# A change to a kernel

A Trainium2 kernel in raw Bass. Each change is traced through the code before it is run; then its result is given, and at the end why.

## The inputs

From the reference program:

~~~python
kernel_name = 'mk_gnn_preln_d1_gnn_r8_3109e3'
_drawn_inputs = setup_inputs
def setup_inputs(seed: int=0):
    np.random.seed(seed)
    _w = jnp.asarray
    def _rec_inputs():
        import jax
        import jax.numpy as jnp
        _gk = jax.random.key(seed)
        x = -0.0003713 + 1 * jax.random.normal(jax.random.fold_in(_gk, 1), (6250, 256), jnp.float32)
        _s = jax.random.randint(jax.random.fold_in(_gk, 2), (100000,), 0, 6250, jnp.int32)
        _d = jax.random.randint(jax.random.fold_in(_gk, 3), (100000,), 0, 6250, jnp.int32)
        _loop = jnp.arange(6250, dtype=jnp.int32)
        src = jnp.concatenate([_s, _d, _loop])
        dst = jnp.concatenate([_d, _s, _loop])
        _o = jnp.argsort(dst, stable=True)
        src = src[_o]
        dst = dst[_o]
        edge_attr_65 = 0.000166551 + 1.00014 * jax.random.normal(jax.random.fold_in(_gk, 11), (206250, 65), jnp.float32)
        return (x, src, dst, edge_attr_65)
    x, src, dst, edge_attr_65 = _rec_inputs()
    def _L0_gnn_setup():
        import jax, jax.numpy as jnp
        import numpy as np
        N_NODES = 6250
        N_EDGES = 100000
        D = 256
        F_EDGE = 64
        LN_EPS = 1e-05
        key = jax.random.key(seed)
        ks = jax.random.split(key, 12)
        s = 0.05
        return {'x': jax.random.normal(ks[0], (N_NODES, D), jnp.float32), 'edge_index': jax.random.randint(ks[1], (2, N_EDGES), 0, N_NODES, jnp.int64), 'edge_attr': jax.random.normal(ks[2], (N_EDGES, F_EDGE + 1), jnp.float32), 'W_e1': jax.random.normal(ks[3], (D, F_EDGE), jnp.float32) * s, 'b_e1': jnp.zeros((D,), jnp.float32), 'W_e2': jax.random.normal(ks[4], (D, D), jnp.float32) * s, 'b_e2': jnp.zeros((D,), jnp.float32), 'W_le': jax.random.normal(ks[5], (D, D), jnp.float32) * s, 'b_le': jnp.zeros((D,), jnp.float32), 'W_g1': jax.random.normal(ks[6], (D, D), jnp.float32) * s, 'b_g1': jnp.zeros((D,), jnp.float32), 'ln_g': jnp.ones((D,), jnp.float32), 'ln_b': jnp.zeros((D,), jnp.float32), 'W_g2': jax.random.normal(ks[7], (D, D), jnp.float32) * s, 'b_g2': jnp.zeros((D,), jnp.float32)}
    _L0_gnn_all = _L0_gnn_setup()
    _L0_gnn_in = {k: v for k, v in _L0_gnn_all.items() if k in ('W_e1', 'b_e1', 'W_e2', 'b_e2', 'W_le', 'b_le', 'W_g1', 'b_g1', 'ln_g', 'ln_b', 'W_g2', 'b_g2')}
    del _L0_gnn_all
    return {'x': x, 'src': src, 'dst': dst, 'edge_attr_65': edge_attr_65, 'L0_gnn_W_e1': _L0_gnn_in['W_e1'], 'L0_gnn_b_e1': _L0_gnn_in['b_e1'], 'L0_gnn_W_e2': _L0_gnn_in['W_e2'], 'L0_gnn_b_e2': _L0_gnn_in['b_e2'], 'L0_gnn_W_le': _L0_gnn_in['W_le'], 'L0_gnn_b_le': _L0_gnn_in['b_le'], 'L0_gnn_W_g1': _L0_gnn_in['W_g1'], 'L0_gnn_b_g1': _L0_gnn_in['b_g1'], 'L0_gnn_ln_g': _L0_gnn_in['ln_g'], 'L0_gnn_ln_b': _L0_gnn_in['ln_b'], 'L0_gnn_W_g2': _L0_gnn_in['W_g2'], 'L0_gnn_b_g2': _L0_gnn_in['b_g2']}
def setup_inputs(seed=0):
    import zlib
    import numpy as np
    out = dict(_drawn_inputs(seed))
    spreads = {'L0_gnn_b_e1': (0.0, 2.0),
     'L0_gnn_b_e2': (0.0, 0.445),
     'L0_gnn_b_le': (0.0, 0.1),
     'L0_gnn_b_g1': (0.0, 2.0),
     'L0_gnn_ln_g': (1.0, 0.2),
     'L0_gnn_ln_b': (0.0, 0.1),
     'L0_gnn_b_g2': (0.0, 0.1)}
    factors = {'edge_attr_65': 4.079, 'L0_gnn_W_e1': 4.893}
    for name, (base, spread) in spreads.items():
        noise = np.random.default_rng([zlib.crc32(name.encode()), seed]).standard_normal(out[name].shape)
        drawn = base * np.exp(spread * noise) if base else spread * noise
        out[name] = jnp.asarray(drawn.astype(out[name].dtype))
    for name, factor in factors.items():
        out[name] = (out[name] * factor).astype(out[name].dtype)
    return out
~~~

## The kernel

This version passes the check below. Parts that the changes do not touch are left out, as marked.

~~~python
import concourse.bass as bass
from concourse import mybir
from contextlib import ExitStack
F32 = mybir.dt.float32
F32R = mybir.dt.float32r
I32 = mybir.dt.int32
ALU = mybir.AluOpType
ACT = mybir.ActivationFunctionType
AX = mybir.AxisListType
N = 6250
E = 206250
D = 256
F = 64
EPS = 1e-05
P = 128
NT = 49
NP = NT * P
LAST = N - (NT - 1) * P
ST = 125
NS = E // ST
TILES = (E + P - 1) // P
FULL = E // P
TAIL = E - FULL * P
UNITS = TILES // 4
GU = 4
GROUPS = (UNITS + GU - 1) // GU
GE = GU * 4 * P
TOP = NP - P
# ... lines 29 to 34 stand in the diff
    ctx = ExitStack()
    with ctx:
        tables = nc.dram_tensor("gather_table", [NP, D], F32, kind="Internal").ap()
        aggd = nc.dram_tensor("aggregate_table", [NP + P, D], F32, kind="Internal").ap()
        def sb(name, shape, dt=F32, c=ctx):
            return c.enter_context(nc.sbuf_tensor(name, shape, dt))
        def sem(name, c=ctx):
            return c.enter_context(nc.semaphore(name))
        bank = [ctx.enter_context(nc.psum_tensor(f"bank{i}", [P, 512], F32)) for i in range(8)]
        ident = sb("ident", [P, P])
        ones = sb("ones", [P, P])
        iota = sb("iota", [P, P])
# ... lines 47 to 49 left out
        wcr = sb("wcr", [P, 2, 2, D], F32R)
        c2r = sb("c2r", [P, D], F32R)
        g1r = sb("g1r", [P, D], F32R)
        onr = sb("onr", [P, P], F32R)
        sidx = sb("sidx", [P, TILES], I32)
        slot = sb("slot", [P, TILES])
        gt = sb("gt", [P, TILES])
        base = sb("base", [P, GROUPS])
        base_i = sb("base_i", [1, GROUPS], I32)
        flag_i = sb("flag_i", [1, 1], I32)
        b1 = sb("b1", [P, 2])
        wc = sb("wc", [P, 2, D])
        c2 = sb("c2", [1, D])
# ... lines 63 to 66 left out
        wgr = sb("wgr", [P, 4, 2, D], F32R)
# ... lines 68 to 70 left out
        def setup(c):
            we2 = sb("we2", [P, 2, D], F32, c)
            wle = sb("wle", [P, 2, D], F32, c)
            wg1 = sb("wg1", [P, 2, D], F32, c)
            wg2 = sb("wg2", [P, 2, D], F32, c)
            btmp = sb("btmp", [P, D], F32, c)
            btmr = sb("btmr", [P, D], F32R, c)
            bg1 = sb("bg1", [1, D], F32, c)
            be2 = sb("be2", [P, 2], F32, c)
            iota_i = sb("iota_i", [P, P], I32, c)
            dst_i = sb("dst_i", [P, TILES], I32, c)
            first_i = sb("first_i", [P, GROUPS], I32, c)
            low2 = sb("low2", [P, 4], F32, c)
# ... lines 84 to 89 stand in the diff
            s_c = sem("s_c", c)
            s_v = sem("s_v", c)
            s_bad = sem("s_bad", c)
            s_f = sem("s_f", c)
            loads = [
                (w1[0:F, :], W_e1T), (w1[F:P, :], W_e1T),
# ... lines 96 to 100 left out
                (wg1[:, :, :], W_g1T.rearrange("(k p) n -> p k n", p=P)),
                (bg1[:, :], b_g1[None, :]),
                (lng[:, :], ln_g),
                (lnb[:, :], ln_b),
                (wg2[:, :, :], W_g2T.rearrange("(k p) n -> p k n", p=P)),
                (bg2[:, :], b_g2[None, :].broadcast_to([P, D])),
            ]
            edges = [
                (dst_i[:, 0:FULL], dst_m), (dst_i[0:TAIL, FULL:TILES], dst[FULL * P:E][:, None]),
                (sidx[:, 0:FULL], src_m), (sidx[0:TAIL, FULL:TILES], src[FULL * P:E][:, None]),
# ... lines 111 to 120 stand in the diff
            def gpsimd(eng):
# ... lines 122 to 134 stand in the diff
                        eng.matmul(bank[0][:, D * k:D * k + D], we2[:, m, P * k:P * k + P], wle[:, m, :],
                                   start=(m == 0), stop=(m == 1))
                for m in range(2):
# ... lines 138 to 145 stand in the diff
                def link(ins):
# ... lines 147 to 203 stand in the diff
            s_bl = sem(f"s_bl{tag}", c)
            s_x = [sem(f"s_x{tag}_{i}", c) for i in range(G)]
            s_st = sem(f"s_st{tag}", c)
            s_ag = sem(f"s_ag{tag}", c)
            s_ep = sem(f"s_ep{tag}", c)
            s_sq = sem(f"s_sq{tag}", c)
            s_rs = sem(f"s_rs{tag}", c)
# ... lines 211 to 259 stand in the diff
                    eng.wait_ge(s_t, g + 1)
                    for k in range(2):
                        last = eng.copy(aggT[:, k, t * P:(t + n) * P], bank[4 + 2 * (g % 2) + k][:, 0:n * P])
                    last.then_inc(s_e, 1)
                def root(g):
                    t, n = NODE_GROUPS[g]
                    eng.wait_ge(s_ep, g + 1)
                    eng.activation(rs[:, t:t + n], rs[:, t:t + n], ACT.Sqrt).then_inc(s_sq, 1)
                root(0)
                for g, (t, n) in enumerate(NODE_GROUPS):
                    if g + 1 < G:
                        root(g + 1)
                    eng.wait_ge(s_n, g + 1)
                    if g >= 2:
                        eng.wait_ge(s_hb, g - 1)
                        eng.wait_ge(s_t, g - 1)
                    for j in range(n):
                        last = eng.activation(h[:, g % 2, j, :], x_sb[:, t + j, :], ACT.Relu,
                                              bias=nb[:, t + j:t + j + 1], scale=rs[:, t + j:t + j + 1])
# ... lines 279 to 284 stand in the diff
                eng.wait_ge(s_id, 1)
                eng.affine_select(out=ident[:, :], in_=ident[:, :], compare_op=ALU.not_equal, fill=1.0,
                                  base=0, pattern=[[-1, P]], channel_multiplier=1).then_inc(s_id, 1)
# ... lines 288 to 298 stand in the diff
                    eng.wait_ge(s_h, g + 1)
                    if g >= 2:
                        eng.wait_ge(s_e, g - 1)
                    for j in range(n):
                        for k in range(2):
# ... lines 304 to 311 stand in the diff
                b = nodes(c, "a")
# ... lines 313 to 337 stand in the diff
                block = c.enter_context(nc.Block())
# ... lines 339 to 362 stand in the diff
                mh = sb("mh", [P, 2, 4, D], F32R, c)
                ml = sb("ml", [P, 2, 4, D], F32R, c)
# ... lines 365 to 377 stand in the diff
                r_t = sem("r_t", c)
                r_mh = sem("r_mh", c)
# ... lines 380 to 386 left out
                LA = [bank[0], bank[1]]
                LB = [bank[2], bank[3], bank[4], bank[5]]
                SG = [bank[6], bank[7]]
# ... lines 390 to 407 stand in the diff
                        if u >= NX:
                            eng.wait_ge(r_t, 2 * (u - NX) + 2)
                        for j in range(4):
                            t = 4 * u + j
# ... lines 412 to 428 stand in the diff
                        for k in range(2):
                            eng.wait_ge(r_l1, 2 * u + k + 1)
# ... lines 431 to 438 left out
                    def onehot(u):
                        if u >= 2:
                            eng.wait_ge(r_oh, u - 1)
                        for j in range(4):
                            t = 4 * u + j
                            last = eng.activation(away[:, u % 2, j, :], iota[:, :], ACT.Abs, bias=slot[:, t:t + 1])
# ... lines 445 to 451 left out
                    def window_out(g):
                        eng.wait_ge(r_sg, min(GU * g + GU, UNITS))
# ... lines 454 to 462 stand in the diff
                    for u in range(UNITS):
                        if u + 1 < UNITS:
                            hidden_high(u + 1)
# ... lines 466 to 472 stand in the diff
                        message_high(u, 1)
                        if u % GU == 0 and u >= GU:
                            window_out(u // GU - 1)
# ... lines 476 to 486 stand in the diff
                        for k in range(2):
                            eng.wait_ge(r_hh, 2 * u + k + 1)
                            eng.scalar_tensor_tensor(out=hl[:, u % 2, k, :], in0=LA[k][:, :], scalar=0.0,
                                                     in1=hh[:, u % 2, k, :].bitcast(F32),
                                                     op0=ALU.max, op1=ALU.subtract).then_inc(r_hl, 1)
# ... lines 492 to 502 left out
                    def message_low(u):
                        if u >= 2:
                            eng.wait_ge(r_sg, u - 1)
                        for q in range(2):
                            eng.wait_ge(r_mh, 2 * u + q + 1)
                            eng.scalar_tensor_tensor(out=ml[:, u % 2, 2 * q:2 * q + 2, :].rearrange("p j n -> p (j n)"),
                                                     in0=LB[(2 * u + q) % 4][:, :], scalar=0.0,
                                                     in1=mh[:, u % 2, 2 * q:2 * q + 2, :].rearrange("p j n -> p (j n)").bitcast(F32),
                                                     op0=ALU.max, op1=ALU.subtract).then_inc(r_ml, 1)
                    def window_add(g):
                        b0 = eng.value_load(base_i[0:1, g:g + 1], min_val=0, max_val=TOP)
                        eng.wait_ge(r_tr, g + 1)
                        if g >= 1:
                            eng.wait_ge(r_ad, g)
# ... lines 517 to 536 stand in the diff
                    if (UNITS - 1) % GU < 2:
                        window_add(GROUPS - 2)
                    window_add(GROUPS - 1)
                @block.tensor
                def _(eng):
                    def first_layer(u):
# ... lines 543 to 549 stand in the diff
                            eng.matmul(LA[k][:, :], w1r[:, 0, k * P:k * P + P], m1[:, u % NM, :], start=True, stop=False)
                            eng.matmul(LA[k][:, :], w1r[:, 1, k * P:k * P + P], m2[:, u % NM, :],
                                       start=False, stop=True).then_inc(r_l1, 1)
# ... lines 553 to 598 left out
        def general_path(tag):
            with ExitStack() as c:
                zz = sb(f"zz{tag}", [P, 2, D], F32, c)
                raw = sb(f"raw{tag}", [F, ST], F32, c)
# ... lines 603 to 628 left out
                with nc.Block() as block:
                    @block.vector
                    def _(eng):
# ... lines 632 to 635 left out
                    def _(eng):
                        eng.memset(low[:, :], 1.0).then_inc(s1, 1)
                        eng.iota(tr_i[:, :], pattern=[[0, 1]], base=NP, channel_multiplier=1).then_inc(s2, 1)
                        eng.wait_ge(s1, 1)
                        eng.affine_select(out=low[:, :], in_=low[:, :], compare_op=ALU.is_gt, fill=0.0,
                                          base=0, pattern=[[-1, P]], channel_multiplier=1)
                    @block.sync
                    def _(eng):
# ... lines 644 to 659 left out
                with nc.Fori(0, NS) as i:
                    with nc.Block() as block:
                        @block.sync
                        def _(eng):
# ... lines 664 to 666 left out
                        def _(eng):
# ... lines 668 to 671 left out
                    with nc.Block() as block:
                        @block.sync
                        def _(eng):
                            e0 = i * ST
                            eng.dma_start(raw[:, :], attrT[1:1 + F, bass.ds(e0, ST)]).then_inc(sl, 16)
# ... lines 677 to 681 left out
                        def _(eng):
# ... lines 683 to 686 left out
                            eng.indirect_dma_start(out=aggd,
                                                   out_offset=bass.IndirectOffsetOnAxis(ap=ti[:, 0:1], axis=0),
                                                   in_=ssum[:, :], in_offset=None, compute_op=ALU.add).then_inc(s_sc, 16)
                            eng.wait_ge(s_sc, 16)
                        @block.tensor
                        def _(eng):
# ... lines 693 to 699 left out
                            eng.matmul(bank[2][0:ST, 0:D], ones[0:1, 0:ST], c2[:, :], start=False, stop=True).then_inc(s_l2, 1)
                            eng.wait_ge(s_ms, 1)
                            eng.matmul(bank[3][0:ST, 0:D], eq[:, :], msr[:, :], start=True, stop=True).then_inc(s_sum, 1)
                        @block.scalar
                        def _(eng):
# ... lines 705 to 709 left out
                        def _(eng):
                            n = [0]
                            def link(ins):
                                n[0] += 1
                                ins.then_inc(s_v, 1)
                                eng.wait_ge(s_v, n[0])
# ... lines 716 to 738 left out
                with nc.Block() as block:
                    @block.sync
                    def _(eng):
# ... lines 742 to 746 left out
                    def _(eng):
# ... lines 748 to 755 left out
                    def _(eng):
# ... lines 757 to 761 left out
        def node_update():
            with ExitStack() as c:
                G = len(NODE_GROUPS)
                x_sb = sb("u_x", [P, NT, D], F32, c)
# ... lines 766 to 798 left out
                def _(eng):
# ... lines 800 to 804 left out
                    for g, (t, n) in enumerate(NODE_GROUPS):
                        eng.wait_ge(u_y, npairs(g + 1))
                        if g < G - 1:
                            eng.dma_start(out[t * P:(t + n) * P, :].rearrange("(t p) d -> p t d", p=P),
                                          x_sb[:, t:t + n, :]).then_inc(u_o, 16)
                        else:
                            eng.dma_start(out[t * P:N, :], x_sb[0:LAST, t, :]).then_inc(u_o, 16)
                    eng.wait_ge(u_o, 16 * G)
                @block.gpsimd
                def _(eng):
                    for g, (t, n) in enumerate(NODE_GROUPS):
# ... lines 816 to 818 left out
                        eng.tensor_tensor(al[:, g % 2, :, 0:n * P], aggT[:, :, t * P:(t + n) * P],
                                          ah[:, g % 2, :, 0:n * P].bitcast(F32), ALU.subtract).then_inc(u_al, 1)
                        eng.wait_ge(u_x[g], 16)
                        eng.tensor_tensor(x_sb[:, t:t + n, :], x_sb[:, t:t + n, :],
                                          bg2[:, :].rearrange("p (a d) -> p a d", a=1).broadcast_to([P, n, D]),
                                          ALU.add).then_inc(u_xb, 1)
                @block.scalar
                def _(eng):
                    def split(g):
# ... lines 828 to 830 left out
                        eng.copy(ah[:, g % 2, :, 0:n * P], aggT[:, :, t * P:(t + n) * P]).then_inc(u_ah, 1)
                    def stash(g):
                        if g >= 4:
                            eng.wait_ge(u_t, g - 3)
                        for i, (p, j, m) in enumerate(pairs(g)):
                            eng.wait_ge(u_g1, npairs(g) + i + 1)
                            eng.copy(g1[:, g % 4, j:j + m, :],
                                     bank[p % 4][:, 0:m * D].rearrange("p (j d) -> p j d", j=m)).then_inc(u_cp, 1)
# ... lines 839 to 842 left out
                    def lift(g):
# ... lines 844 to 854 left out
                        eng.copy(rh[:, g % 3, :, 0:n * P], rt[:, g % 2, :, 0:n * P]).then_inc(u_rh, 1)
# ... lines 856 to 867 left out
                def _(eng):
                    eng.memset(x_sb[96:P, NT - 1, :], 0.0).then_inc(u_z, 1)
# ... lines 870 to 876 left out
                    def moments(g):
# ... lines 878 to 883 left out
                        eng.tensor_scalar(rs[:, t:t + n], mv[:, t:t + n, 1], EPS, None, ALU.add).then_inc(u_ep, 1)
# ... lines 885 to 893 left out
                    def low(g):
                        n = NODE_GROUPS[g][1]
                        eng.wait_ge(u_rh, g + 1)
                        eng.tensor_tensor(rl[:, g % 3, :, 0:n * P], rt[:, g % 2, :, 0:n * P],
                                          rh[:, g % 3, :, 0:n * P].bitcast(F32), ALU.subtract).then_inc(u_rl, 1)
                    def finish(g):
                        t, n = NODE_GROUPS[g]
                        eng.wait_ge(u_xb, g + 1)
                        for i, (p, j, m) in enumerate(pairs(g)):
                            eng.wait_ge(u_g2, npairs(g) + i + 1)
                            eng.tensor_tensor(x_sb[:, t + j:t + j + m, :],
                                              bank[6 + p % 2][:, 0:m * D].rearrange("p (j d) -> p j d", j=m),
                                              x_sb[:, t + j:t + j + m, :], ALU.add).then_inc(u_y, 1)
# ... lines 907 to 917 left out
                def _(eng):
# ... lines 919 to 944 left out
                    def down(g):
                        eng.wait_ge(u_rl, g + 1)
                        for i, (p, j, m) in enumerate(pairs(g)):
                            if g >= 1:
                                eng.wait_ge(u_y, npairs(g - 1) + i + 1)
                            for q in range(m):
                                last = product(bank[6 + p % 2][:, q * D:q * D + D], rh[:, g % 3, :, :],
                                               rl[:, g % 3, :, :], 2, (j + q) * P, True)
                            last.then_inc(u_g2, 1)
                    for s in range(G + 5):
                        if s < G:
                            up(s)
                        if 0 <= s - 3 < G:
# ... lines 958 to 965 stand in the diff
            general_path("b")
# ... lines 967 to 974 left out
    data = [
        ("x", w["x"]), ("src", w["src"]), ("dst", w["dst"]),
        ("src_m", w["src"][:FULL * P].reshape(FULL, P).T), ("dst_m", w["dst"][:FULL * P].reshape(FULL, P).T),
        ("pol_m", w["edge_attr_65"][:FULL * P, 0].reshape(FULL, P).T), ("pol", w["edge_attr_65"][:, 0]),
        ("first", w["dst"][::GE]),
        ("attrT", _np.ascontiguousarray(w["edge_attr_65"].T)),
# ... lines 981 to 997 left out
~~~

## The check

Each version is built for the chip and then run in the instruction-level simulator with its race detector on. The run must end, and the outputs must be finite and agree with the reference within bounds. A version can fail by a data race, a semaphore race, a deadlock, NaN or inf, wrong values, a read of memory that it has not written, or a refusal by the build. The simulator fills memory that was never written with NaN and refuses most reads of bytes that still belong to an earlier tile.

## Change 1, to the kernel above

~~~diff
--- before.py
+++ after.py
@@ -29,6 +29,11 @@
 NR = 3
 NX = 4
 NM = 4
+AHEAD = 5
+FUSE = 8
+SPLIT = 9
+GATES = 4
+OWN = 5
 NODE_GROUPS = [(4 * g, min(4, NT - 4 * g)) for g in range((NT + 3) // 4)]
 def gnn(nc, x, src, dst, src_m, dst_m, pol_m, pol, first, attrT, W_e1T, b_e1, b_e1r, W_e2, b_e2, W_leT, b_le,
         W_g1T, b_g1, ln_g, ln_b, W_g2T, b_g2, out):
@@ -84,6 +89,7 @@
             bad = sb("bad", [P, 1], F32, c)
             s_w = sem("s_w", c)
             s_i = sem("s_i", c)
+            s_g = sem("s_g", c)
             s_m = sem("s_m", c)
             s_io = sem("s_io", c)
             s_z = sem("s_zp", c)
@@ -111,10 +117,10 @@
                 (gt[:, 0:FULL], pol_m), (gt[0:TAIL, FULL:TILES], pol[FULL * P:E][:, None]),
                 (first_i[:, :], first[None, :].broadcast_to([P, GROUPS])),
             ]
-            def sync(eng):
+            def weights(eng):
                 for dst_ap, src_ap in loads:
                     eng.dma_start(dst_ap, src_ap).then_inc(s_w, 16)
-            def scalar(eng):
+            def indices(eng):
                 eng.wait_ge(s_z, 3)
                 for dst_ap, src_ap in edges:
                     eng.dma_start(dst_ap, src_ap).then_inc(s_i, 16)
@@ -122,13 +128,30 @@
                 eng.memset(dst_i[:, FULL:TILES], 0).then_inc(s_z, 1)
                 eng.memset(sidx[:, FULL:TILES], 0).then_inc(s_z, 1)
                 eng.memset(gt[:, FULL:TILES], 0.0).then_inc(s_z, 1)
-                eng.memset(ones[:, :], 1.0)
-                eng.memset(onr[:, :].bitcast(F32), 1.0)
-                eng.memset(c2r[:, :].bitcast(F32), 0.0)
-                eng.memset(g1r[:, :].bitcast(F32), 0.0)
+                eng.memset(ones[:, :], 1.0).then_inc(s_m, 1)
+                eng.memset(onr[:, :].bitcast(F32), 1.0).then_inc(s_m, 1)
+                eng.memset(c2r[:, :].bitcast(F32), 0.0).then_inc(s_m, 1)
+                eng.memset(g1r[:, :].bitcast(F32), 0.0).then_inc(s_m, 1)
                 eng.memset(w1r[:, 1, :].bitcast(F32), 0.0).then_inc(s_m, 1)
                 eng.iota(iota_i[:, :], pattern=[[1, P]], base=0, channel_multiplier=0).then_inc(s_io, 1)
-            def tensor(eng):
+                eng.wait_ge(s_z, 3)
+                eng.wait_ge(s_m, 5)
+                eng.wait_ge(s_io, 1)
+                eng.memset(m2[64:P, :, :].bitcast(F32), 0.0).then_inc(r_m2, 1)
+                eng.wait_ge(r_m2, 1)
+                eng.memset(m2[64:65, :, :].bitcast(F32), 1.0).then_inc(r_m2, 1)
+                eng.wait_ge(r_m2, 2)
+                eng.memset(m2[96:97, :, :].bitcast(F32), 1.0).then_inc(r_m2, 1)
+                eng.wait_ge(r_m2, 3)
+            def gates(eng):
+                eng.wait_ge(s_i, 16 * len(edges))
+                for i, (c0, c1) in enumerate([(0, TILES // 2), (TILES // 2, TILES)]):
+                    eng.tensor_scalar(gt[:, c0:c1], gt[:, c0:c1], 0.0, 1.0, ALU.max, ALU.min).then_inc(s_g, 1)
+                    yield
+                    eng.wait_ge(s_g, i + 1)
+                    eng.tensor_scalar(gt[:, c0:c1], gt[:, c0:c1], 0.01, None, ALU.add)
+                    yield
+            def fuse(eng):
                 eng.wait_ge(s_w, 16 * len(loads))
                 for k in range(2):
                     for m in range(2):
@@ -138,8 +161,9 @@
                     last = eng.matmul(bank[1][0:1, 0:D], be2[:, m:m + 1], wle[:, m, :],
                                       start=(m == 0), stop=(m == 1))
                 last.then_inc(s_c, 1)
+            def count_bad(eng):
                 eng.wait_ge(s_bad, 1)
-                eng.wait_ge(s_m, 1)
+                eng.wait_ge(s_m, 5)
                 eng.matmul(bank[2][0:1, 0:1], bad[:, 0:1], ones[:, 0:1], start=True, stop=True).then_inc(s_f, 1)
             def vector(eng):
                 n = [0]
@@ -147,57 +171,69 @@
                     n[0] += 1
                     ins.then_inc(s_v, 1)
                     eng.wait_ge(s_v, n[0])
-                eng.wait_ge(s_io, 1)
-                eng.tensor_copy(iota[:, :], iota_i[:, :])
-                eng.memset(low2[:, :], 0.0)
-                eng.wait_ge(s_i, 16 * len(edges))
-                eng.tensor_copy(base[:, :], first_i[:, :])
-                eng.tensor_copy(slot[:, :], dst_i[:, :])
-                link(eng.tensor_scalar(gt[:, :], gt[:, :], 0.0, 1.0, ALU.max, ALU.min))
-                link(eng.tensor_scalar(gt[:, :], gt[:, :], 0.01, None, ALU.add))
-                link(eng.tensor_scalar(base[:, :], base[:, :], float(TOP), None, ALU.min))
-                eng.tensor_copy(base_i[:, :], base[0:1, :])
                 w = 4 * GU
                 m = FULL // w
                 sv = slot[:, 0:m * w].rearrange("p (g k) -> p g k", k=w)
                 bv = base[:, 0:m].rearrange("p (g k) -> p g k", k=1).broadcast_to([P, m, w])
-                eng.tensor_tensor(sv, sv, bv, ALU.subtract)
-                link(eng.tensor_scalar(slot[:, m * w:TILES], slot[:, m * w:TILES], base[:, m:m + 1], None, ALU.subtract))
+                eng.wait_ge(s_io, 1)
+                eng.tensor_copy(iota[:, :], iota_i[:, :])
+                eng.memset(low2[:, :], 0.0)
+                yield
+                eng.wait_ge(s_i, 16 * len(edges))
+                eng.tensor_copy(base[:, :], first_i[:, :])
+                link(eng.tensor_copy(slot[:, :], dst_i[:, :]))
+                link(eng.tensor_scalar(base[:, :], base[:, :], float(TOP), None, ALU.min))
+                yield
+                eng.tensor_copy(base_i[:, :], base[0:1, :])
+                eng.tensor_tensor(sv, bv, sv, ALU.subtract)
+                link(eng.tensor_scalar(slot[:, m * w:TILES], slot[:, m * w:TILES], -1.0, base[:, m:m + 1],
+                                       ALU.mult, ALU.add))
+                yield
                 eng.tensor_reduce(low2[:, 0:1], slot[:, 0:FULL], axis=AX.X, op=ALU.max)
+                yield
                 eng.tensor_reduce(low2[:, 1:2], slot[:, 0:FULL], axis=AX.X, op=ALU.min)
+                yield
                 eng.tensor_copy(low2[0:TAIL, 2:3], slot[0:TAIL, FULL:TILES])
                 link(eng.tensor_copy(low2[0:TAIL, 3:4], slot[0:TAIL, FULL:TILES]))
-                link(eng.tensor_scalar(low2[:, 0:4:2], low2[:, 0:4:2], float(P - 1), None, ALU.is_gt))
-                link(eng.tensor_scalar(low2[:, 1:4:2], low2[:, 1:4:2], 0.0, None, ALU.is_lt))
+                link(eng.tensor_scalar(low2[:, 0:4:2], low2[:, 0:4:2], 0.0, None, ALU.is_gt))
+                link(eng.tensor_scalar(low2[:, 1:4:2], low2[:, 1:4:2], float(1 - P), None, ALU.is_lt))
                 eng.tensor_reduce(bad[:, 0:1], low2[:, :], axis=AX.X, op=ALU.max).then_inc(s_bad, 1)
-                eng.tensor_scalar(slot[:, :], slot[:, :], -1.0, None, ALU.mult)
-                eng.wait_ge(s_c, 1)
-                eng.wait_ge(s_m, 1)
-                link(eng.tensor_copy(wc[:, :, :], bank[0][:, :].rearrange("p (k n) -> p k n", k=2)))
-                link(eng.tensor_copy(c2[:, :], bank[1][0:1, 0:D]))
-                eng.tensor_copy(c2r[0:1, :], c2[:, :])
+                yield
+                eng.wait_ge(s_w, 16 * len(loads))
+                eng.wait_ge(s_m, 5)
                 eng.tensor_copy(g1r[0:1, :], bg1[:, :])
                 eng.tensor_copy(wgr[:, 0, :, :], wg1[:, :, :])
-                eng.tensor_copy(wgr[:, 2, :, :], wg2[:, :, :])
-                eng.tensor_copy(wcr[:, 0, :, :], wc[:, :, :])
+                link(eng.tensor_copy(wgr[:, 2, :, :], wg2[:, :, :]))
+                yield
+                eng.tensor_tensor(g1r[32:33, :], bg1[:, :], g1r[0:1, :].bitcast(F32), ALU.subtract)
+                eng.tensor_tensor(wgr[:, 1, :, :], wg1[:, :, :], wgr[:, 0, :, :].bitcast(F32), ALU.subtract)
+                yield
+                eng.tensor_tensor(wgr[:, 3, :, :], wg2[:, :, :], wgr[:, 2, :, :].bitcast(F32), ALU.subtract)
                 eng.tensor_copy(w1r[:, 0, :], w1[:, :])
                 link(eng.tensor_copy(btmr[64:65, :], btmp[64:65, :]))
+                yield
                 link(eng.tensor_copy(btmr[96:97, :], btmp[96:97, :]))
-                eng.tensor_tensor(g1r[32:33, :], bg1[:, :], g1r[0:1, :].bitcast(F32), ALU.subtract)
-                eng.tensor_tensor(wgr[:, 1, :, :], wg1[:, :, :], wgr[:, 0, :, :].bitcast(F32), ALU.subtract)
-                eng.tensor_tensor(wgr[:, 3, :, :], wg2[:, :, :], wgr[:, 2, :, :].bitcast(F32), ALU.subtract)
-                eng.tensor_tensor(c2r[32:33, :], c2[:, :], c2r[0:1, :].bitcast(F32), ALU.subtract)
-                eng.tensor_tensor(wcr[:, 1, :, :], wc[:, :, :], wcr[:, 0, :, :].bitcast(F32), ALU.subtract)
                 eng.tensor_tensor(w1r[0:F, 1, :], w1[0:F, :], w1r[0:F, 0, :].bitcast(F32), ALU.subtract)
                 eng.tensor_copy(w1r[64:65, 1, :], btmp[64:65, :])
                 eng.tensor_tensor(w1r[96:97, 1, :], btmp[96:97, :], btmr[96:97, :].bitcast(F32), ALU.subtract)
+                yield
+                eng.wait_ge(s_c, 1)
+                link(eng.tensor_copy(wc[:, :, :], bank[0][:, :].rearrange("p (k n) -> p k n", k=2)))
+                link(eng.tensor_copy(c2[:, :], bank[1][0:1, 0:D]))
+                yield
+                eng.tensor_copy(c2r[0:1, :], c2[:, :])
+                link(eng.tensor_copy(wcr[:, 0, :, :], wc[:, :, :]))
+                eng.tensor_tensor(c2r[32:33, :], c2[:, :], c2r[0:1, :].bitcast(F32), ALU.subtract)
+                eng.tensor_tensor(wcr[:, 1, :, :], wc[:, :, :], wcr[:, 0, :, :].bitcast(F32), ALU.subtract)
+                yield
                 eng.wait_ge(s_f, 1)
                 eng.tensor_copy(flag_i[:, :], bank[2][0:1, 0:1])
-            return {"sync": sync, "scalar": scalar, "gpsimd": gpsimd, "tensor": tensor, "vector": vector}
+                yield
+            return {"weights": weights, "indices": indices, "gpsimd": gpsimd, "gates": gates, "fuse": fuse, "count_bad": count_bad,
+                    "vector": vector}
         def nodes(c, tag):
             x_sb = sb(f"x_sb{tag}", [P, NT, D], F32, c)
             h = sb(f"h{tag}", [P, 2, 4, D], F32, c)
-            hb = sb(f"hb{tag}", [P, 2, 4, D], F32, c)
             nb = sb(f"nb{tag}", [P, NT], F32, c)
             G = len(NODE_GROUPS)
             s_z = sem(f"s_z{tag}", c)
@@ -211,49 +247,50 @@
             s_n = sem(f"s_n{tag}", c)
             s_h = sem(f"s_h{tag}", c)
             s_hb = sem(f"s_hb{tag}", c)
-            s_o = [sem(f"s_o{tag}_{i}", c) for i in range(2)]
+            s_o = sem(f"s_o{tag}", c)
             s_t = sem(f"s_t{tag}", c)
             s_e = sem(f"s_e{tag}", c)
             s_id = sem(f"s_id{tag}", c)
-            def loads(eng):
+            def loads(eng, between=None):
                 for g, (t, n) in enumerate(NODE_GROUPS[:-1]):
                     eng.dma_start(x_sb[:, t:t + n, :],
                                   x[t * P:(t + n) * P, :].rearrange("(t p) d -> p t d", p=P)).then_inc(s_x[g], 16)
                     if g == 0:
                         eng.dma_start(ble[:, :], b_le[None, :].broadcast_to([P, D])).then_inc(s_bl, 16)
+                    if g == AHEAD and between is not None:
+                        between(eng)
                 eng.wait_ge(s_z, 1)
                 eng.dma_start(x_sb[0:LAST, NT - 1, :], x[(NT - 1) * P:N, :]).then_inc(s_x[-1], 16)
             def stores(eng):
                 for g, (t, n) in enumerate(NODE_GROUPS):
                     eng.wait_ge(s_hb, g + 1)
                     eng.dma_start(tables[t * P:(t + n) * P, :].rearrange("(t p) d -> p t d", p=P),
-                                  hb[:, g % 2, 0:n, :]).then_inc(s_o[g % 2], 16)
-                for i in range(2):
-                    eng.wait_ge(s_o[i], 16 * len(range(i, G, 2)))
+                                  x_sb[:, t:t + n, :]).then_inc(s_o, 16)
+                    yield g
+                eng.wait_ge(s_o, 16 * G)
             def vector(eng):
                 eng.memset(x_sb[96:P, NT - 1, :], 0.0).then_inc(s_z, 1)
-                for s in range(G + 2):
+                for s in range(G + 1):
                     if s < G:
                         t, n = NODE_GROUPS[s]
                         eng.wait_ge(s_x[s], 16)
                         for k in range(t, t + n):
                             last = eng.bn_stats(st[:, k, :], x_sb[:, k, :])
                         last.then_inc(s_st, 1)
-                    if 1 <= s <= G:
-                        t, n = NODE_GROUPS[s - 1]
-                        eng.wait_ge(s_st, s)
+                        eng.wait_ge(s_st, s + 1)
                         for k in range(t, t + n):
                             last = eng.bn_aggr(mv[:, k, :], st[:, k, :])
                         last.then_inc(s_ag, 1)
-                        eng.wait_ge(s_ag, s)
+                        eng.wait_ge(s_ag, s + 1)
                         eng.tensor_scalar(rs[:, t:t + n], mv[:, t:t + n, 1], EPS, None, ALU.add).then_inc(s_ep, 1)
-                    if s >= 2:
-                        t, n = NODE_GROUPS[s - 2]
-                        eng.wait_ge(s_sq, s - 1)
+                    if s >= 1:
+                        t, n = NODE_GROUPS[s - 1]
+                        eng.wait_ge(s_sq, s)
                         eng.reciprocal(rs[:, t:t + n], rs[:, t:t + n]).then_inc(s_rs, 1)
-                        eng.wait_ge(s_rs, s - 1)
+                        eng.wait_ge(s_rs, s)
                         eng.scalar_tensor_tensor(out=nb[:, t:t + n], in0=mv[:, t:t + n, 0], scalar=-1.0,
                                                  in1=rs[:, t:t + n], op0=ALU.mult, op1=ALU.mult).then_inc(s_n, 1)
+                    yield s
             def scalar(eng):
                 def evacuate(g):
                     t, n = NODE_GROUPS[g]
@@ -279,6 +316,7 @@
                     last.then_inc(s_h, 1)
                     if g >= 1:
                         evacuate(g - 1)
+                    yield g
                 evacuate(G - 1)
             def gpsimd(eng):
                 eng.memset(ident[:, :], 0.0).then_inc(s_id, 1)
@@ -288,11 +326,10 @@
                 eng.wait_ge(s_bl, 16)
                 for g, (t, n) in enumerate(NODE_GROUPS):
                     eng.wait_ge(s_h, g + 1)
-                    if g >= 2:
-                        eng.wait_ge(s_o[g % 2], 16 * (g // 2))
-                    eng.tensor_tensor(hb[:, g % 2, 0:n, :], h[:, g % 2, 0:n, :],
+                    eng.tensor_tensor(x_sb[:, t:t + n, :], h[:, g % 2, 0:n, :],
                                       ble[:, :].rearrange("p (a d) -> p a d", a=1).broadcast_to([P, n, D]),
                                       ALU.add).then_inc(s_hb, 1)
+                    yield g
             def tensor(eng):
                 eng.wait_ge(s_id, 2)
                 for g, (t, n) in enumerate(NODE_GROUPS):
@@ -304,8 +341,39 @@
                             last = eng.transpose(bank[4 + 2 * (g % 2) + k][:, j * P:j * P + P],
                                                  h[:, g % 2, j, k * P:k * P + P], ident[:, :])
                     last.then_inc(s_t, 1)
+                    yield g
             return {"loads": loads, "stores": stores, "vector": vector, "scalar": scalar, "gpsimd": gpsimd,
                     "tensor": tensor}
+        r_load = [sem(f"r_load{i}") for i in range(NR)]
+        r_m2 = sem("r_m2")
+        r_rh = sem("r_rh")
+        r_rl = sem("r_rl")
+        r_cp = [sem(f"r_cp{i}") for i in range(NM)]
+        r_l1 = sem("r_l1")
+        early = ExitStack()
+        raw = sb("raw", [F, NR, 1024], F32, early)
+        m1 = sb("m1", [P, NM, 512], F32R, early)
+        m2 = sb("m2", [P, NM, 512], F32R, early)
+        def part(u):
+            return raw[:, (u // 2) % NR, 512 * (u % 2):512 * (u % 2) + 512]
+        def loaded(eng, u):
+            eng.wait_ge(r_load[(u // 2) % NR], 16 * ((u // 2) // NR + 1))
+        def load_raw(eng, n):
+            w = min(1024, E - 1024 * n)
+            eng.dma_start(raw[:, n % NR, 0:w], attrT[1:1 + F, 1024 * n:1024 * n + w]).then_inc(r_load[n % NR], 16)
+        def raw_high(eng, u):
+            loaded(eng, u)
+            if u >= NM:
+                eng.wait_ge(r_l1, 2 * (u - NM) + 2)
+            eng.copy(m1[0:F, u % NM, :], part(u)).then_inc(r_rh, 1)
+        def raw_low(eng, u):
+            loaded(eng, u)
+            eng.wait_ge(r_rh, u + 1)
+            eng.tensor_tensor(m1[F:P, u % NM, :], part(u), m1[0:F, u % NM, :].bitcast(F32),
+                              ALU.subtract).then_inc(r_rl, 1)
+        def second(eng, u):
+            eng.wait_ge(r_rh, u + 1)
+            eng.dma_start(m2[0:F, u % NM, :].bitcast(F32), m1[0:F, u % NM, :].bitcast(F32)).then_inc(r_cp[u % NM], 16)
         def prepare():
             with ExitStack() as c:
                 a = setup(c)
@@ -313,25 +381,45 @@
                 block = c.enter_context(nc.Block())
                 @block.sync
                 def _(eng):
-                    b["loads"](eng)
-                    a["sync"](eng)
-                    b["stores"](eng)
+                    b["loads"](eng, a["indices"])
+                    a["weights"](eng)
+                    for n in range(NR):
+                        load_raw(eng, n)
+                    for g in b["stores"](eng):
+                        if g == SPLIT:
+                            for u in range(3):
+                                second(eng, u)
                 @block.scalar
                 def _(eng):
-                    a["scalar"](eng)
-                    b["scalar"](eng)
+                    for g in b["scalar"](eng):
+                        if g == SPLIT:
+                            for u in range(3):
+                                raw_high(eng, u)
                 @block.gpsimd
                 def _(eng):
                     a["gpsimd"](eng)
-                    b["gpsimd"](eng)
+                    gates = a["gates"](eng)
+                    for g in b["gpsimd"](eng):
+                        if g >= GATES and g % 2 == 0:
+                            next(gates, None)
+                    for _ in gates:
+                        pass
                 @block.tensor
                 def _(eng):
-                    b["tensor"](eng)
-                    a["tensor"](eng)
+                    for g in b["tensor"](eng):
+                        if g == FUSE:
+                            a["fuse"](eng)
+                    a["count_bad"](eng)
                 @block.vector
                 def _(eng):
-                    b["vector"](eng)
-                    a["vector"](eng)
+                    own = a["vector"](eng)
+                    for step in b["vector"](eng):
+                        if step >= OWN:
+                            next(own, None)
+                    for _ in own:
+                        pass
+                    for u in range(3):
+                        raw_low(eng, u)
         def nodes_again():
             with ExitStack() as c:
                 b = nodes(c, "b")
@@ -339,24 +427,26 @@
                 @block.sync
                 def _(eng):
                     b["loads"](eng)
-                    b["stores"](eng)
+                    for _ in b["stores"](eng):
+                        pass
                 @block.scalar
                 def _(eng):
-                    b["scalar"](eng)
+                    for _ in b["scalar"](eng):
+                        pass
                 @block.gpsimd
                 def _(eng):
-                    b["gpsimd"](eng)
+                    for _ in b["gpsimd"](eng):
+                        pass
                 @block.tensor
                 def _(eng):
-                    b["tensor"](eng)
+                    for _ in b["tensor"](eng):
+                        pass
                 @block.vector
                 def _(eng):
-                    b["vector"](eng)
+                    for _ in b["vector"](eng):
+                        pass
         def edge_path():
             with ExitStack() as c:
-                raw = sb("raw", [F, NR, 1024], F32, c)
-                m1 = sb("m1", [P, NM, 512], F32R, c)
-                m2 = sb("m2", [P, NM, 512], F32R, c)
                 hh = sb("hh", [P, 2, 2, 512], F32R, c)
                 hl = sb("hl", [P, 2, 2, 512], F32R, c)
                 hx = sb("hx", [P, NX, 4, D], F32, c)
@@ -365,13 +455,7 @@
                 oh = sb("oh", [P, 3, 4, P], F32R, c)
                 away = sb("away", [P, 2, 4, P], F32, c)
                 agw = sb("agw", [P, 2, D], F32, c)
-                r_load = [sem(f"r_load{i}", c) for i in range(NR)]
                 r_hx = [sem(f"r_hx{i}", c) for i in range(NX)]
-                r_m2 = sem("r_m2", c)
-                r_rh = sem("r_rh", c)
-                r_rl = sem("r_rl", c)
-                r_cp = [sem(f"r_cp{i}", c) for i in range(NM)]
-                r_l1 = sem("r_l1", c)
                 r_hh = sem("r_hh", c)
                 r_hl = sem("r_hl", c)
                 r_l2 = sem("r_l2", c)
@@ -390,18 +474,13 @@
                 block = c.enter_context(nc.Block())
                 @block.sync
                 def _(eng):
-                    def second(u):
-                        eng.wait_ge(r_rh, u + 1)
-                        eng.dma_start(m2[0:F, u % NM, :].bitcast(F32), m1[0:F, u % NM, :].bitcast(F32)).then_inc(r_cp[u % NM], 16)
-                    for n in range((UNITS + 1) // 2):
-                        if n >= NR:
-                            second(2 * (n - NR))
-                            second(2 * (n - NR) + 1)
-                            eng.wait_ge(r_rl, 2 * (n - NR) + 2)
-                        w = min(1024, E - 1024 * n)
-                        eng.dma_start(raw[:, n % NR, 0:w], attrT[1:1 + F, 1024 * n:1024 * n + w]).then_inc(r_load[n % NR], 16)
+                    for n in range(NR, (UNITS + 1) // 2):
+                        for u in range(max(3, 2 * (n - NR)), 2 * (n - NR) + 2):
+                            second(eng, u)
+                        eng.wait_ge(r_rl, 2 * (n - NR) + 2)
+                        load_raw(eng, n)
                     for u in range(2 * ((UNITS + 1) // 2 - NR), UNITS):
-                        second(u)
+                        second(eng, u)
                 @block.gpsimd
                 def _(eng):
                     for u in range(UNITS):
@@ -412,17 +491,8 @@
                             eng.indirect_dma_start(out=hx[:, u % NX, j, :], out_offset=None, in_=tables,
                                                    in_offset=bass.IndirectOffsetOnAxis(ap=sidx[:, t:t + 1], axis=0)
                                                    ).then_inc(r_hx[u % NX], 16)
-                def part(u):
-                    return raw[:, (u // 2) % NR, 512 * (u % 2):512 * (u % 2) + 512]
-                def loaded(eng, u):
-                    eng.wait_ge(r_load[(u // 2) % NR], 16 * ((u // 2) // NR + 1))
                 @block.scalar
                 def _(eng):
-                    def raw_high(u):
-                        loaded(eng, u)
-                        if u >= NM:
-                            eng.wait_ge(r_l1, 2 * (u - NM) + 2)
-                        eng.copy(m1[0:F, u % NM, :], part(u)).then_inc(r_rh, 1)
                     def hidden_high(u):
                         if u >= 2:
                             eng.wait_ge(r_l2, 2 * (u - 2) + 2)
@@ -454,9 +524,6 @@
                         if g >= 2:
                             eng.wait_ge(r_tr, g - 1)
                         eng.copy(agw[:, g % 2, :], SG[g % 2][:, 0:D]).then_inc(r_ev, 1)
-                    raw_high(0)
-                    raw_high(1)
-                    raw_high(2)
                     hidden_high(0)
                     onehot(0)
                     onehot_end(0)
@@ -466,7 +533,7 @@
                         if u >= 1:
                             onehot_end(u)
                         if u + 3 < UNITS:
-                            raw_high(u + 3)
+                            raw_high(eng, u + 3)
                         if u + 1 < UNITS:
                             onehot(u + 1)
                         message_high(u, 0)
@@ -476,11 +543,6 @@
                     window_out(GROUPS - 1)
                 @block.vector
                 def _(eng):
-                    def raw_low(u):
-                        loaded(eng, u)
-                        eng.wait_ge(r_rh, u + 1)
-                        eng.tensor_tensor(m1[F:P, u % NM, :], part(u), m1[0:F, u % NM, :].bitcast(F32),
-                                          ALU.subtract).then_inc(r_rl, 1)
                     def hidden_low(u):
                         if u >= 2:
                             eng.wait_ge(r_l2, 2 * (u - 2) + 2)
@@ -517,20 +579,13 @@
                         to = aggT[:, :, bass.ds(b0, P)]
                         eng.tensor_tensor(to, to, SG[g % 2][:, 0:2 * P].rearrange("p (k n) -> p k n", k=2),
                                           ALU.add).then_inc(r_ad, 1)
-                    eng.memset(m2[64:P, :, :].bitcast(F32), 0.0).then_inc(r_m2, 1)
-                    eng.wait_ge(r_m2, 1)
-                    eng.memset(m2[64:65, :, :].bitcast(F32), 1.0)
-                    eng.memset(m2[96:97, :, :].bitcast(F32), 1.0).then_inc(r_m2, 1)
-                    raw_low(0)
-                    raw_low(1)
-                    raw_low(2)
                     hidden_low(0)
                     for u in range(UNITS):
                         if u + 1 < UNITS:
                             hidden_low(u + 1)
                         total(u)
                         if u + 3 < UNITS:
-                            raw_low(u + 3)
+                            raw_low(eng, u + 3)
                         message_low(u)
                         if u % GU == 2 and u >= GU:
                             window_add(u // GU - 1)
@@ -543,7 +598,7 @@
                         eng.wait_ge(r_rl, u + 1)
                         eng.wait_ge(r_cp[u % NM], 16 * (u // NM + 1))
                         if u == 0:
-                            eng.wait_ge(r_m2, 2)
+                            eng.wait_ge(r_m2, 3)
                         for k in range(2):
                             if u >= 1:
                                 eng.wait_ge(r_hl, 2 * (u - 1) + k + 1)
@@ -958,8 +1013,9 @@
                             turn(s - 3)
                         if 0 <= s - 5 < G:
                             down(s - 5)
-        prepare()
-        edge_path()
+        with early:
+            prepare()
+            edge_path()
         crowded = nc.values_load(flag_i[0:1, 0:1], min_val=0, max_val=P)
         with nc.If(crowded > 0):
             nodes_again()
~~~

### Trace

1. Hunks in order.
- Constants `AHEAD=5, FUSE=8, SPLIT=9, GATES=4, OWN=5`.
- Setup: new `s_g`; `sync`/`scalar` become `weights`/`indices`. GpSimd's memsets of `ones`, `onr`, `c2r`, `g1r` and `w1r` each bump `s_m`, and it also fills `m2` rows 64..127 with `r_m2`.
- `gt` clamping moves to GpSimd `gates`. Tensor work splits into `fuse` (banks 0, 1) and `count_bad` (bank 2).
- Setup vector becomes a generator, with `slot` computed already negated.
- Nodes: `hb` goes and GpSimd writes `x_sb` in place. One `s_o` replaces two, the vector pipeline is one step shorter, and the functions become generators.
- `raw`, `m1`, `m2` and their semaphores are allocated before `prepare`. Units 0..2 of raw_high, raw_low and second, and raw loads 0..2, move into `prepare`.
- `nodes_again` drains its generators. `edge_path` starts loads at `NR`, and first_layer waits `r_m2` 3.

2. Constants: NT=49, G=13, FULL=1611, TAIL=42, TILES=1612, UNITS=403, GROUPS=101, m=100, m*w=1600.

3. Is the negated slot the same value? Formerly (dst-base)*-1; now `tensor_tensor(sv, bv, sv, subtract)` gives base-dst for columns 0..1599. `-1.0, base[:, m:m+1], mult, add` gives base-dst for 1600..1611. The integers are exact in fp32. The test was dst-base > 127 or < 0. Now columns 1 and 3 (min and copy) use `is_lt` -127, and columns 0 and 2 (max and copy) use `is_gt` 0. Rows past 42 in columns 2 and 3 hold 0 from the memset and give 0 under both tests. The values agree.

4. Same-engine order in the vector generator. `base` copy, then `link(slot copy)`: the linked later instruction on a FIFO engine covers both. `link(base min)` precedes `base_i` and the subtractions. The linked tail write covers `sv` before the reduces. `wgr[:,0]` and `g1r[0:1]` precede `link(wgr 2)`, and their residuals come after it. `w1r[:,0]` and `btmr[64:65]` precede a link; `btmr[96:97]` is linked before its subtraction. `c2r[0:1]` precedes `link(wcr 0)`, then `c2r[32:33]` reads it. `wc` and `c2` are linked. The counter `n[0]` stays on one engine, so interleaving does not disturb it.

5. Memsets against vector writes: `g1r`, `w1r` and `c2r` are memset on GpSimd, and vector now waits `s_m` 5 in the `s_w` piece before touching any. With five increments in all, 5 means every one. `ones` in `count_bad` also waits 5.

6. `gt` ownership. The tail memset is by GpSimd, `indices` waits `s_z` 3, and `gates` waits the full `s_i`. Halves are 0..805 and 806..1611. Each clamp bumps `s_g`, and the add waits `i+1`: 1, then 2. Vector no longer writes `gt`. The four pieces fall at g=4,6,8,10. The final adds have no increment, but nothing in this block reads `gt`, and the readers are in the next Block.

7. In-place `x_sb`: can GpSimd overwrite rows still being read? The write for g waits `s_h` g+1. Scalar's activation, the last reader, carries that increment, and it waited `s_n`, which vector raised after bn_stats of g. The chain covers both readers. The store waits `s_hb` g+1 and nobody rewrites the region, so `h` alone needs recycling: scalar's g>=2 waits `s_hb` g-1 and `s_t` g-1. `s_o` is awaited only at 16*13=208, the whole total, so mixed DMA increments cannot satisfy it early. `x_sb` is freed after that.

8. Vector and scalar pipeline, possible deadlock. Step 0: ep 1. Step 1: ep 2, waits sq 1 from root(0), gives n 1. Scalar g=0 runs root(1) (needs ep 2), then waits n 1, which is met. Middle: scalar g=8 runs root(9), needing ep 10 from vector step 9; step 9 then needs sq 9, which is root(8), issued at g=7. Last: scalar g=11 runs root(12) on ep 13 at step 12; step 13 waits sq 13. No cycle.

9. Inserted waits. Sync issues x loads 0..5, then `indices` waiting `s_z` 3 from GpSimd's opening memsets, which wait on nothing foreign. The last x load waits a vector memset that is vector's first instruction. Weights and raw loads follow without waits. Vector pieces at steps 5..13 wait only `s_io`, `s_i`, `s_w`, `s_m` and vector's own `s_v`; the `s_c` piece comes after the loop. Tensor's `fuse` after g=8 waits `s_w` only. `s_f` needs tensor to finish, which needs scalar and hence vector's node steps, already done. Scalar at 9 waits `r_load` from loads issued before any store. Sync at store 9 waits `r_rh` 1..3 from scalar past its own iteration 9, which needs no store. `raw_low` runs after these. No cycle appears.

10. PSUM: transposes and evacuations use banks 4..7; fuse uses 0 and 1, read after `s_c`; count uses 2, read after `s_f`. In bank 0 the k=1 group's start clears bits only after the k=0 group is complete. No shared bank is unordered.

11. Carry-over into `edge_path`. Do DMAs left in flight matter? `second(0..2)` raise `r_cp[0..2]` to 16, and first_layer waits 16 for each. Raw load 2 is awaited by `loaded` for units 4 and 5. These semaphores sit on `ctx` and are not released. Units: n=3 gives range(3,2), empty, and `r_rl` 2 is already met, so slot 0 is free. n=4 gives second(3) and `r_rl` 4, with raw_high(3) run at u=0. n=201 reaches second(397). The final loop does 398..402. No unit is missed or repeated. Raw_high from u=4 waits `r_l1`, so slot 0 of `m1` is reused after the matmuls, themselves behind `r_cp` and `r_rl`.

12. `m2`: rows 64..127 zeroed, row 64 after `r_m2` 1, row 96 after 2; the total of 3 matches the new wait. The copies hit rows 0..63, so they are disjoint. Start partitions 64 and 96 are quadrant starts.

13. Space in `prepare` grows by 28672 - 8192 = 20480 B. Printed persistent buffers are about 39.6 KB, setup 18.7 KB, nodes 58.6 KB, early 28.7 KB, together about 145.5 KB. The unseen allocations (`aggT`, probably 50176 B, plus `w1`, `w1r`, `st`, `mv`, `rs`, `ble`, `bg2`) are likely near 57 KB. That gives about 202.6 KB against about 212,800 B. The exact total cannot be formed since those lines are left out, but several KB seem to remain. `edge_path` holds the same buffers as before.

14. Operand rules: the GpSimd instructions touch SBUF only. The early stack is opened before `c` and closed after both paths, so nesting stays last-in first-out. `nodes_again` passes no `between` and drains each generator.

15. Weighing: no ordering hole, cycle or wrong constant was found. The riskiest new access is GpSimd's write over `x_sb`, closed by `eng.wait_ge(s_h, g + 1)`; next are the carried `m2` copies, closed by `eng.wait_ge(r_cp[u % NM], 16 * (u // NM + 1))`. The leftover risk is the unseen SBUF total. The forecast is a pass.

Verdict before the run: it passes the check (chance of passing: 84 in 100).

### Result

The version passed the check.

## Why change 1 passed

A near version failed with a data race:

~~~text
RaceCondition: Serialization hazard (Pool instruction with Q7 core 4 writing SBUF partitions 64-79 then Pool instruction with Q7 core 0 writing SBUF partitions 64-79): the earlier instruction is Pool instruction #7 and engine Pool is only synchronized with Pool instructions through #4 when the current instruction issues; two Q7 cores both reading, or both writing, the same 16 SBUF partitions at the same time can corrupt data and hang the Pool engine (seen on trn2 hardware). Make the Pool engine wait for the earlier instruction's completion before it issues the current one.
Earlier instruction:
[cut]
~~~

From that version to this one (the hunks that bear on the fault; 11 others are left out):

~~~diff
--- before.py
+++ after.py
@@ -126,14 +129,27 @@
                 eng.memset(sidx[:, FULL:TILES], 0).then_inc(s_z, 1)
                 eng.memset(gt[:, FULL:TILES], 0.0).then_inc(s_z, 1)
-                eng.memset(m2[64:P, :, :].bitcast(F32), 0.0).then_inc(r_m2, 1)
-                eng.memset(ones[:, :], 1.0)
-                eng.memset(onr[:, :].bitcast(F32), 1.0)
-                eng.memset(c2r[:, :].bitcast(F32), 0.0)
-                eng.memset(g1r[:, :].bitcast(F32), 0.0)
+                eng.memset(ones[:, :], 1.0).then_inc(s_m, 1)
+                eng.memset(onr[:, :].bitcast(F32), 1.0).then_inc(s_m, 1)
+                eng.memset(c2r[:, :].bitcast(F32), 0.0).then_inc(s_m, 1)
+                eng.memset(g1r[:, :].bitcast(F32), 0.0).then_inc(s_m, 1)
                 eng.memset(w1r[:, 1, :].bitcast(F32), 0.0).then_inc(s_m, 1)
                 eng.iota(iota_i[:, :], pattern=[[1, P]], base=0, channel_multiplier=0).then_inc(s_io, 1)
+                eng.wait_ge(s_z, 3)
+                eng.wait_ge(s_m, 5)
+                eng.wait_ge(s_io, 1)
+                eng.memset(m2[64:P, :, :].bitcast(F32), 0.0).then_inc(r_m2, 1)
                 eng.wait_ge(r_m2, 1)
                 eng.memset(m2[64:65, :, :].bitcast(F32), 1.0).then_inc(r_m2, 1)
+                eng.wait_ge(r_m2, 2)
                 eng.memset(m2[96:97, :, :].bitcast(F32), 1.0).then_inc(r_m2, 1)
+                eng.wait_ge(r_m2, 3)
+            def gates(eng):
+                eng.wait_ge(s_i, 16 * len(edges))
+                for i, (c0, c1) in enumerate([(0, TILES // 2), (TILES // 2, TILES)]):
+                    eng.tensor_scalar(gt[:, c0:c1], gt[:, c0:c1], 0.0, 1.0, ALU.max, ALU.min).then_inc(s_g, 1)
+                    yield
+                    eng.wait_ge(s_g, i + 1)
+                    eng.tensor_scalar(gt[:, c0:c1], gt[:, c0:c1], 0.01, None, ALU.add)
+                    yield
             def fuse(eng):
                 eng.wait_ge(s_w, 16 * len(loads))
~~~

The easiest place to break was GpSimd's setup run. It mixes memsets over all partitions, such as `eng.memset(c2r[:, :].bitcast(F32), 0.0)`, with `m2` memsets that start at partition 64 or 96.

The rule comes from the message: in a Pool instruction the Q7 cores count from the operand's start partition. Core 4 therefore writes partitions 64-79 of a memset starting at 0, while core 0 writes them in `eng.memset(m2[64:P, :, :].bitcast(F32), 0.0)`. The Trainium skill adds that consecutive Pool instructions are no barrier between cores.

In the near version no wait stood before that write; `eng.wait_ge(r_m2, 1)` came only after it. Instruction #7 is likely the `gt` memset and the current one likely `m2[64:P]`; the pair is cut from the message.

Here `s_m` is raised by all five memsets. `eng.wait_ge(s_z, 3)`, `eng.wait_ge(s_m, 5)` and `eng.wait_ge(s_io, 1)` precede the first `m2` write. Waits for `r_m2` 1, 2 and 3 follow the three `m2` writes, so the next full-partition instruction also starts after them. `gates` starts at partition 0, and its add waits for `s_g`.

On a chip. No chip run of this version is shown, and a pass in the simulator leaves that open.

The trace in hindsight. Step 5 counted the five `s_m` increments but only for the vector writes and the tensor read. Step 12 followed `r_m2` 1, 2 and 3 but for byte overlap inside `m2`. Neither asked which Q7 core writes partitions 64-79, so the waits on `s_z`, `s_m` and `s_io` ahead of the `m2` memsets were never given their reason, and step 15 ranked `x_sb` as the riskiest access. 

Step 13 rested on left-out allocations and a guessed `aggT`; the pass settles that the space fits. It also leaves no cycle or race reported in the interleaving of steps 8, 9 and 11.

To carry over. When Pool instructions with different start partitions are placed next to each other, map each one's Q7 cores from its own start partition. Check that a wait or an explicit drain orders Pool after every earlier instruction in which another core also reads, or also writes, the same 16 partitions, even where the buffers differ.
